# A change to a kernel

A Trainium2 kernel in Tile. Each change is traced through the code before it is run; then its result is given, and at the end why.

## The inputs

The reference program's inputs, by name, type and shape:

~~~text
x: float32 [2, 1024, 256]
cond_2048: float32 [2, 512]
cond_1024: float32 [2, 256]
mask_BxS_ik0: int32 [2, 1024]
mask_BxS_ff1: float32 [2, 1024]
L0_cond_ln_g: float32 [256]
L0_cond_ln_b: float32 [256]
L0_cond_ada_w: float32 [768, 512]
L0_cond_ada_b: float32 [768]
L0_cond_in_proj_w: float32 [1024, 256]
L0_cond_conv_w: float32 [512, 4]
L0_cond_conv_b: float32 [512]
L0_cond_x_proj_w: float32 [96, 512]
L0_cond_dt_proj_w: float32 [512, 64]
L0_cond_dt_proj_b: float32 [512]
L0_cond_A_log: float32 [512, 16]
L0_cond_D_param: float32 [512]
L0_cond_out_proj_w: float32 [256, 512]
L1_cond_norm1_g: float32 [256]
L1_cond_norm1_b: float32 [256]
L1_cond_norm2_g: float32 [256]
L1_cond_norm2_b: float32 [256]
L1_cond_Wx: float32 [512, 256]
L1_cond_bx: float32 [512]
L1_cond_Wz: float32 [512, 256]
L1_cond_bz: float32 [512]
L1_cond_Wf: float32 [256, 512]
L1_cond_bf: float32 [256]
L1_cond_Wada: float32 [768, 512]
L1_cond_bada: float32 [768]
L1_cond_Wc1: float32 [512, 512]
L1_cond_bc1: float32 [512]
L1_cond_Wc2: float32 [512, 512]
L1_cond_bc2: float32 [512]
L1_cond_Wdbc1: float32 [96, 512]
L1_cond_Wdt1: float32 [512, 64]
L1_cond_bdt1: float32 [512]
L1_cond_Alog1: float32 [512, 16]
L1_cond_Dp1: float32 [512]
L1_cond_Wdbc2: float32 [96, 512]
L1_cond_Wdt2: float32 [512, 64]
L1_cond_bdt2: float32 [512]
L1_cond_Alog2: float32 [512, 16]
L1_cond_Dp2: float32 [512]
L2_cond_norm_scale: float32 [256]
L2_cond_norm_bias: float32 [256]
L2_cond_Wq: float32 [256, 256]
L2_cond_bq: float32 [256]
L2_cond_Wk: float32 [256, 256]
L2_cond_bk: float32 [256]
L2_cond_Wv: float32 [256, 256]
L2_cond_bv: float32 [256]
L2_cond_film_emb_W: float32 [512, 512]
L2_cond_film_emb_b: float32 [512]
L2_cond_film_norm_scale: float32 [256]
L2_cond_film_norm_bias: float32 [256]
L2_cond_film_out_W: float32 [256, 256]
L2_cond_film_out_b: float32 [256]
L3_cond_norm_w: float32 [256]
L3_cond_norm_b: float32 [256]
L3_cond_q_w: float32 [256, 256]
L3_cond_q_b: float32 [256]
L3_cond_k_w: float32 [256, 256]
L3_cond_k_b: float32 [256]
L3_cond_v_w: float32 [256, 256]
L3_cond_v_b: float32 [256]
L3_cond_emb_w: float32 [512, 512]
L3_cond_emb_b: float32 [512]
L3_cond_sb_norm_w: float32 [256]
L3_cond_sb_norm_b: float32 [256]
L3_cond_out_w: float32 [256, 256]
L3_cond_out_b: float32 [256]
~~~

## The kernel

This version passes the check below. Parts that the changes do not touch are left out, as marked.

~~~python
from contextlib import ExitStack
import concourse.bass as bass
import concourse.tile as tile
from concourse import mybir
from concourse._compat import with_exitstack
from concourse.bass import ts
from concourse.bass_utils import run_bass_kernel_spmd
from concourse.masks import make_identity
F32 = mybir.dt.float32
I32 = mybir.dt.int32
AF = mybir.ActivationFunctionType
ALU = mybir.AluOpType
AX = mybir.AxisListType
B, T, D, DI, N, R = 2, 1024, 256, 512, 16, 64
H, DH = 16, 16
P = 128
NT = T // P
NS, DS = 4, 32
NK = N // NS
EPS = 1e-5
NEG = -1e30
RATES = (1750, 1750, 1000, 1100, 1250, 1250)
RATES3 = (640, 400)
_COLS = {}
_NCOLS = 0
for _name, _n in (
    ("ln_g0", 2), ("ln_b0", 2), ("ada_b0", 4), ("conv_w", 16), ("conv_b", 4),
    ("dt_b0", 4), ("D0", 4), ("Alog0", 64),
    ("n2g", 2), ("n2b", 2), ("bx", 4), ("bz", 4), ("bc1", 4), ("bc2", 4),
    ("dt_b1", 4), ("dt_b2", 4), ("D1", 4), ("D2", 4), ("Alog1", 64), ("Alog2", 64),
    ("ng2", 2), ("nb2", 2), ("bk2", 2), ("bv2", 2), ("emb_b2", 4), ("fg2", 2), ("fb2", 2),
    ("ng3", 2), ("nb3", 2), ("bq3", 4), ("bk3", 4), ("emb_b3", 4), ("fg3", 2), ("fb3", 2),
    ("mask3", 16),
):
    _COLS[_name] = (_NCOLS, _n)
    _NCOLS += _n
_ROWS = {n: i for i, n in enumerate(("bf1", "bq2", "bo2", "bv3", "bo3"))}
@with_exitstack
def kernel_body(ctx: ExitStack, tc: tile.TileContext, a: dict, out: bass.AP):
    nc = tc.nc
    const = ctx.enter_context(tc.tile_pool(name="const", bufs=1))
    wp = ctx.enter_context(tc.tile_pool(name="wp", bufs=1))
    act = ctx.enter_context(tc.tile_pool(name="act", bufs=15))
    hbp = ctx.enter_context(tc.tile_pool(name="hbp", bufs=8))
    small = ctx.enter_context(tc.tile_pool(name="small", bufs=2))
    dram = ctx.enter_context(tc.tile_pool(name="dram", bufs=1, space=bass.MemoryType.DRAM))
    home = [act]
    def abuf(shape=(P, T), dtype=F32, pool=None):
        return (pool or home[0]).tile(list(shape), dtype, tag="act", name="act_t")
    psum = []
    def wide():
        return psum[-1].tile([P, T], F32, tag="dA", name="dA_t", bufs=2)
    def bank(tag=None):
        tag = tag or mode["bank"]
        return psum[-1].tile([P, 512], F32, tag=tag, name=f"{tag}_t", bufs=banks[tag])
    banks = {"bank": 2, "ys": 2, "av": 1, "sc": 6}
    mode = {"bank": "bank", "part": False, "tail": False, "least": 640}
    def hb():
        return hbp.tile([P, T], F32, tag="hb", name="hb_t")
    def dbuf(shape, name):
        return dram.tile(list(shape), F32, tag=name, name=name)
    work, held = [0], [0]
    def mm(o, w, x, **kw):
        work[0] += x.shape[-1]
        nc.tensor.matmul(o, w, x, **kw)
    def flip(o, x):
        work[0] += P // 2
        nc.tensor.transpose(o, x, ident)
    delayed = []
    def later(slots, what):
        if mode["tail"]:
            what()
        else:
            delayed.append([slots, what])
    def flush(slots=None):
        for v in list(delayed):
            v[0] -= 1
            if slots is None or v[0] <= 0:
                delayed.remove(v)
                v[1]()
    def save(slots, to, t):
        later(slots, lambda: nc.sync.dma_start(to, t))
    cols = const.tile([P, _NCOLS], F32, tag="cols", name="cols")
    nc.sync.dma_start(cols, a["cols"])
    cT = const.tile([P, 4, B], F32, tag="cT", name="cT")
    nc.sync.dma_start(cT, a["condT"])
    mcol_i = const.tile([P, B * NT], I32, tag="mcol_i", name="mcol_i")
    nc.sync.dma_start(mcol_i, a["mask_i_cols"])
    ident = const.tile([P, P], F32, tag="ident", name="ident")
    make_identity(nc, ident)
    ones = const.tile([1, P], F32, tag="ones", name="ones")
    nc.gpsimd.memset(ones, 1.0)
    eps = const.tile([P, 1], F32, tag="eps", name="eps")
    nc.gpsimd.memset(eps, EPS)
    one = const.tile([P, 1], F32, tag="one", name="one")
    nc.gpsimd.memset(one, 1.0)
    blk = const.tile([P, P], F32, tag="blk", name="blk")
# ... lines 98 to 107 left out
    fold = const.tile([P, DS], F32, tag="fold", name="fold")
    nc.vector.tensor_reduce(fold, ident.rearrange("p (c n) -> p c n", n=NS), AX.X, ALU.add)
    keep = const.tile([P, B * NT], F32, tag="keep", name="keep")
    nc.vector.tensor_scalar(keep, mcol_i, 1.0, None, ALU.not_equal)
    def col(name, i=0, n=1):
        at, size = _COLS[name]
        assert i + n <= size
        return cols[:, at + i : at + i + n]
    def row(name):
        t = small.tile([P, D], F32, tag="row", name="row", bufs=1)
        nc.sync.dma_start(t, a["rows"][0, ts(_ROWS[name], D)].partition_broadcast(P))
        return t
    negA = []
    for i in range(3):
        t = const.tile([P, 64], F32, tag=f"negA{i}", name=f"negA{i}")
        nc.scalar.activation(t, col(f"Alog{i}", 0, 64), AF.Exp)
        nc.vector.tensor_scalar_mul(t, t, -1.0)
        negA.append(t)
    sc = const.tile([P, 4, B], F32, tag="sc", name="sc")
    nc.scalar.activation(sc, cT, AF.Silu)
    nc.scalar.preload_act_table_set("natural_log_exp_and_others")
    def small_t(shape, tag, bufs=2):
        return small.tile(list(shape), F32, tag=tag, name=tag, bufs=bufs)
    def load_k(name, width):
        tiles = []
        for k in range(4):
            t = abuf((P, width))
            nc.sync.dma_start(t, a[name][ts(k, P), :width])
            tiles.append(t)
        return tiles
    def cond_cols(w, bias, n, aff):
        o = const.tile([P, n, B], F32, tag=f"cc_{bias}", name=f"cc_{bias}")
        held[0] += 1
        ps = bank()
        for c in range(n):
            for k in range(4):
                mm(
                    ps[:, c * B : (c + 1) * B], w[k][:, ts(c, P)], sc[:, k, :],
                    start=(k == 0), stop=(k == 3),
                )
# ... lines 148 to 154 left out
    def cond_rows(w, scb, brow, at, b, name, res):
        def make():
            ps = bank()
            for k in range(4):
                mm(ps[:, :D], scb[:, k, b, :], w[k][:, at : at + D], start=(k == 0), stop=False)
            mm(ps[:, :D], ones, brow[:, at : at + D], start=False, stop=True)
            return ps
        def use(ps):
            o = const.tile([P, D], F32, tag=name, name=name)
            nc.scalar.copy(o, ps[:, :D])
            res.append(o)
        return make, use
    def affine(mod, scale_at, shift_at, g, bias, name):
        s = const.tile([P, 2, B], F32, tag=f"{name}s", name=f"{name}s")
        o = const.tile([P, 2, B], F32, tag=f"{name}o", name=f"{name}o")
        for c in range(2):
            nc.vector.tensor_scalar(
                s[:, c, :], mod[:, scale_at + c, :], 1.0, None, ALU.add
            )
            nc.vector.scalar_tensor_tensor(
                o[:, c, :], s[:, c, :], col(bias, c), mod[:, shift_at + c, :], ALU.mult, ALU.add
            )
            nc.vector.tensor_scalar(s[:, c, :], s[:, c, :], col(g, c), None, ALU.mult)
        return s, o
    def spread_cond():
        scb = abuf((P, 4, B, P))
        nc.scalar.copy(scb, sc.unsqueeze(3).to_broadcast([P, 4, B, P]))
        return scb
    cond = {"gate1": [], "s1": [], "o1": []}
    def cond_first():
        w = load_k("ada_w0", 2 * D)
        for _ in cond_cols(w, "ada_b0", 4, (2, 0, "ln_g0", "ln_b0", "aff0")):
            pass
        def gates():
            scb = spread_cond()
            brow, w = abuf((1, D)), abuf((P, 4, D))
            nc.sync.dma_start(brow, a["ada_row0"][:, 2 * D :])
            nc.sync.dma_start(
                w, a["ada_w0"][:, 2 * D :].rearrange("(k p) m -> p k m", p=P)
            )
# ... lines 195 to 203 left out
    def cond_later():
        scb = spread_cond()
        brow = abuf((1, 3 * D))
        nc.sync.dma_start(brow, a["ada_row1"])
        w = load_k("ada_w1", 3 * D)
        g1 = abuf((P, 2, D))
        nc.sync.dma_start(g1[:, 0, :], a["norm1_g"].partition_broadcast(P))
        nc.sync.dma_start(g1[:, 1, :], a["norm1_b"].partition_broadcast(P))
        yield 5 * T
        made = []
# ... lines 214 to 220 left out
        for b in range(B):
# ... lines 222 to 226 left out
            nc.gpsimd.tensor_tensor(s, s, g1[:, 0, :], ALU.mult)
            cond["s1"].append(s)
            cond["o1"].append(o)
            yield
    def cond_last():
        for i in (2, 3):
            w = load_k(f"emb_w{i}", 2 * D)
            yield 4 * T
            yield from cond_cols(
                w, f"emb_b{i}", 4, (0, 2, f"fg{i}", f"fb{i}", f"aff{i}")
            )
            yield
    def weight(name, k, width, at=0, k0=0, slots=0, tag=None):
        t = wp.tile(
            [P, k, width], F32, tag=tag or f"w{k * width}", name=f"w_{name}",
            bufs=4 if tag is None and k * width == 1024 else 1,
        )
        src = a[name].rearrange("(k p) m -> p k m", p=P)[:, k0 : k0 + k, at : at + width]
        if slots:
            save(slots, t, src)
        else:
            nc.sync.dma_start(t, src)
        return t
    def weight64(name, slots=0):
        t = wp.tile([R, DI], F32, tag="dt", name=f"w_{name}")
        if slots:
            save(slots, t, a[name])
        else:
            nc.sync.dma_start(t, a[name])
        return t
    def positions(src, i):
        return src[ts(i, 512), :].rearrange("(t p) d -> p t d", p=P)
    def pipe(*pairs):
        waiting = []
        for make, use in pairs:
            if len(waiting) == banks["bank"]:
                last = waiting.pop(0)
                last[0](last[1])
                held[0] -= 1
                if mode["part"]:
                    yield
            waiting.append((use, make()))
            held[0] += 1
            yield
        for use, ps in waiting:
            use(ps)
            held[0] -= 1
            yield
    def stats(src, mv):
        for j in range(4):
            st = small_t((P, 6), "st", 4)
            nc.vector.bn_stats(st, src[:, j, :])
            nc.vector.bn_aggr(mv[:, j, :], st)
    def root(mv):
        r = small_t((P, mv.shape[1]), "rstd", 4)
        nc.scalar.activation(r, mv[:, :, 1], AF.Ln, bias=eps)
        nc.scalar.activation(r, r, AF.Exp, scale=-0.5)
        return r
    def refine(mv, r):
        q = small_t((P, mv.shape[1]), "newt", 4)
        nc.vector.scalar_tensor_tensor(q, mv[:, :, 1], EPS, r, ALU.add, ALU.mult)
        nc.vector.tensor_tensor(q, q, r, ALU.mult)
        nc.vector.tensor_scalar(q, q, -0.5, 1.5, ALU.mult, ALU.add)
        nc.vector.tensor_tensor(r, r, q, ALU.mult)
        nc.vector.scalar_tensor_tensor(q, mv[:, :, 0], -1.0, r, ALU.mult, ALU.mult)
        return q
    def scaled(src, r, q):
        o = abuf((P, 4, D))
        for j in range(4):
            nc.scalar.activation(
                o[:, j, :], src[:, j, :], AF.Identity,
                bias=q[:, j : j + 1], scale=r[:, j : j + 1],
            )
        return o
    def normed(src, res):
        mv = small_t((P, 4 * len(src), 2), "mv", 4)
        for i, t in enumerate(src):
            stats(t, mv[:, ts(i, 4), :])
            yield
        r = root(mv)
        yield mode["least"] * 3 // 2
        q = refine(mv, r)
        yield
        for i, t in enumerate(src):
            res.append(scaled(t, r[:, ts(i, 4)], q[:, ts(i, 4)]))
            yield
    def silu(t):
        nc.scalar.activation(t, t, AF.Silu)
        nc.scalar.preload_act_table_set("natural_log_exp_and_others")
    def channels(src, dst, func, scale, bias, halves=(0, 1)):
        def turn(i, c):
            ps = bank()
            for j in range(4):
                flip(ps[:, ts(j, P)], src[halves.index(i)][:, j, ts(c, P)])
            return ps
        def take(i, c, ps):
            nc.scalar.activation(
                dst[c][:, ts(i, 512)], ps, AF.Identity, bias=bias(c), scale=scale(c)
            )
# ... lines 326 to 334 left out
    def project(w, src, m, ch, ps=None):
        ps = bank() if ps is None else ps
        n = len(src)
        for k in range(n):
            mm(
                ps, w[k // 2][:, k % 2, ts(m, P)], src[k][:, ts(ch, 512)],
                start=(k == 0), stop=(k == n - 1),
            )
        return ps
    def projected(w, src, func, bias, res, keep=True, to=None, count=None):
        def take(m, ch, ps):
            if ch == 0:
                res.append(abuf())
            kw = {} if bias is None else {"bias": bias(m)}
            nc.scalar.activation(res[-1][:, ts(ch, 512)], ps, AF.Identity, **kw)
        def leave(m):
            if func is AF.Silu:
                silu(res[-1])
            if to is not None:
                save(2, to[ts(m, P), :], res[-1])
            if not keep:
                res.pop()
            if count is not None:
                later(2, lambda: count.append(m))
        def ended(m, ch, ps):
            take(m, ch, ps)
            held[0] -= 1
            if ch == 1:
                if func is AF.Silu:
                    yield
                leave(m)
                yield
        waiting = []
        for m in range(4):
            for ch in range(2):
                if len(waiting) == banks["bank"]:
                    yield from ended(*waiting.pop(0))
                waiting.append((m, ch, project(w, src, m, ch)))
                held[0] += 1
                yield
        for v in waiting:
            yield from ended(*v)
    def by_position(w, src, t2, bias=None):
        ps = bank().rearrange("p (t d) -> p t d", t=2)
        n = len(src)
        for i in range(2):
            for k in range(n):
                mm(
                    ps[:, i, :], src[k][:, ts(2 * t2 + i, P)], w[:, k, :],
                    start=(k == 0), stop=(bias is None and k == n - 1),
                )
            if bias is not None:
                mm(ps[:, i, :], ones, bias[0:1, :], start=False, stop=True)
        return ps
    def twice(v, n=2):
        return v.unsqueeze(1).to_broadcast([P, n, D])
    def diag(v, name=None, out=None):
        t = small_t((P, P), name) if out is None else out
        nc.scalar.activation(t, ident, AF.Identity, scale=v)
        return t
    def ssm_inputs(key, u, w_xp, w_dt, dt_b, st):
        dbl = abuf((R + 2 * N, T))
        def low(ch):
            ps = bank()
            for k in range(4):
                mm(
                    ps[: R + 2 * N, :], w_xp[:, k, :], u[k][:, ts(ch, 512)],
                    start=(k == 0), stop=(k == 3),
                )
            return ps
        def take(ch, ps):
            nc.scalar.copy(dbl[:, ts(ch, 512)], ps[: R + 2 * N, :])
# ... lines 407 to 423 left out
        def high(d, ch):
            held[0] += 1
            ps = bank()
            mm(ps, w_dt[:, ts(d, P)], dbl[:R, ts(ch, 512)], start=True, stop=True)
            return ps
        def parts(d, ch, ps, dt, dtu):
            held[0] -= 1
            nc.scalar.activation(dt[:, ts(ch, 512)], ps, AF.Abs, bias=col(dt_b, d))
            if key == "00" and d == 0:
                nc.vector.tensor_scalar(
                    dtu[:, ts(ch, 512)], ps, col(dt_b, d), 0.0, ALU.add, ALU.max
                )
            else:
                nc.scalar.activation(dtu[:, ts(ch, 512)], ps, AF.Relu, bias=col(dt_b, d))
        def both(d, o, x, y, op):
            if key == "00" and d == 0:
                nc.vector.tensor_tensor(o[:, :512], x[:, :512], y[:, :512], op)
                nc.gpsimd.tensor_tensor(o[:, 512:], x[:, 512:], y[:, 512:], op)
            else:
                nc.gpsimd.tensor_tensor(o, x, y, op)
# ... lines 444 to 466 left out
    def layer0(b, st):
# ... lines 468 to 486 left out
        def smooth(m):
            nc.scalar.activation(u[m], u[m], AF.Silu)
            save(2, st["u"][ts(m, P), :], u[m])
# ... lines 490 to 508 left out
        for m in range(4 if b else 0):
# ... lines 510 to 512 left out
            def conv(ch):
                ps = bank()
                for j in range(4):
                    lag = j if ch == 0 else 0
                    mm(
                        ps[:, lag:], dg[3 - j], xin[:, 512 * ch + lag - j : 512 * ch + 512 - j],
                        start=(j == 0), stop=(j == 3),
                    )
                return ps
            def shifted(ch, ps):
                nc.scalar.activation(t[:, ts(ch, 512)], ps, AF.Identity, bias=col("conv_b", m))
# ... lines 524 to 530 left out
            save(2, st["u"][ts(m, P), :], t)
            u.append(t)
        yield from ssm_inputs(f"0{b}", u, w_xp, w_dt, "dt_b0", st)
        yield from projected(
            w_in[1:], xn, AF.Silu, None, [], False, st["g"], st["gates"]
        )
    def layer1(b, st1, st2):
        mz = []
        xn = []
        def way(i):
            return [weight(f"c{i}_w", 2, DI, 0, k) for k in (0, 2)]
        def one_way(i, st, wz):
            w_xp, w_dt = weight(f"xp_w{i}", 4, R + 2 * N, slots=2), weight64(f"dt_w{i}", 2)
            st["u"] = dbuf((DI, T), f"u{i}{b}")
            z = []
            yield from projected(
                wz, mz, AF.Identity, lambda m: col(f"bc{i}", m), z, True, st["u"]
            )
            yield from ssm_inputs(f"{i}{b}", z, w_xp, w_dt, f"dt_b{i}", st)
        def first():
            xt = yield from halves_of(x_of[1][b])
            w_z, w_x = [[weight("xz_w", 2, DI, at)] for at in (DI, 0)]
            st1["x"] = dbuf((T, D), f"x1{b}")
            skip = []
            yield from normed(xt, skip)
            for v in skip:
                nc.vector.tensor_tensor(v, v, twice(cond["s1"][b], 4), ALU.mult)
                nc.gpsimd.tensor_tensor(v, v, twice(cond["o1"][b], 4), ALU.add)
                yield
            o = []
            yield from normed(skip, o)
            for i, v in enumerate(skip):
                nc.gpsimd.tensor_tensor(v, v, twice(cond["gate1"][b], 4), ALU.mult)
                nc.gpsimd.tensor_tensor(xt[i], xt[i], v, ALU.add)
                save(3, positions(st1["x"], i), xt[i])
                yield
            xn.extend(abuf() for _ in range(2))
            yield from channels(
                o, xn, AF.Identity, lambda c: col("n2g", c), lambda c: col("n2b", c)
            )
            yield from projected(
                w_z, xn, AF.Identity, lambda m: col("bz", m), mz
            )
            wz1 = way(1)
            st2["g"] = dbuf((DI, T), f"g1{b}")
            yield from projected(
                w_x, xn, AF.Silu, lambda m: col("bx", m), [], False, st2["g"], st2["gates"]
            )
            wz2.append(way(2))
            yield from one_way(1, st1, wz1)
        def second():
            yield from one_way(2, st2, wz2[0])
        wz2 = []
        return first(), second()
    def load_src(src, bias, halves=(0, 1)):
        far = bias is not None and mode["tail"]
        xt = [abuf((P, 4, D)) for _ in halves]
        for i, t in zip(halves, xt):
            nc.sync.dma_start(t, positions(src, i))
            if far:
                nc.gpsimd.tensor_tensor(t, t, twice(bias, 4), ALU.add)
        return xt, None if far else bias
    def residual(y, w, xt, bias, dst, t2s=range(NT // 2)):
        def use(t2, ps):
            xr = xt[(t2 - t2s[0]) // 2][:, ts(t2 % 2, 2), :]
            nc.vector.tensor_tensor(xr, xr, ps, ALU.add)
            if dst is not None:
                save(2, dst[ts(t2, 2 * P), :].rearrange("(t p) d -> p t d", p=P), xr)
        return pipe(*(
            (lambda t2=t2: by_position(w, y, t2, bias), lambda ps, t2=t2: use(t2, ps))
            for t2 in t2s
        ))
    x_of = {n: [[] for _ in range(B)] for n in (1, 2, 3)}
    class Behind:
        def __init__(self):
            self.queue = []
            self.soon = []
            self.credit = 0
        def add(self, *steps):
            self.queue.extend(steps)
        def first(self, steps, slots):
            self.soon.append([slots, steps])
        def step(self):
            while self.queue or self.soon:
                if self.soon and self.soon[0][0] <= 0 and (held[0] == 0 or not self.queue):
                    self.queue.insert(0, self.soon.pop(0)[1])
                if not self.queue:
                    return 0
                at = work[0]
                try:
                    least = next(self.queue[0])
                    return max(work[0] - at, least or mode["least"])
                except StopIteration:
                    self.queue.pop(0)
            return 0
        def slot(self, columns):
            flush(1)
            for v in self.soon:
                v[0] -= 1
            self.credit = min(self.credit + columns, 2 * T)
            while (self.queue or self.soon) and self.credit > 0:
                cost = self.step()
                if not cost:
                    break
                self.credit -= cost
        def until(self, done):
            while not done():
                if delayed:
                    flush()
                    continue
                for v in self.soon:
                    v[0] = 0
                assert self.queue or self.soon
                self.step()
    behind = Behind()
    class Scan:
        def __init__(self, key, nA, Dp, rev, gate, add=None):
            self.st = {"key": key, "have": [], "gates": []}
            self.nA, self.Dp, self.rev, self.gate, self.add = nA, Dp, rev, gate, add
            self.bc = [[None] * NK, [None] * NK]
            self.sp, self.ys, self.rest = {}, {}, {}
        def load_bc(self, k):
            for w in range(2):
                t = bcp.tile([P, T], F32, tag="bc", name="bc")
                at = w * N + k * NS
                nc.sync.dma_start(
                    t,
                    self.st["bc"][at : at + NS, :].unsqueeze(0).to_broadcast([DS, NS, T]),
                )
                self.bc[w][k] = t
        def load_spread(self, c, w):
            behind.until(lambda: len(self.st["have"]) > c // 4)
            t = spread.tile([P, T], F32, tag=f"sp{w}", name=f"sp{w}")
            nc.sync.dma_start(
                t,
                self.st["dt"][w, c * DS : (c + 1) * DS, :]
                .unsqueeze(1).to_broadcast([DS, NS, T]),
            )
            self.sp[c, w] = t
        def load_rest(self, d):
            srcs = {"u": self.st["u"]}
            if self.add is not None:
                srcs["y"] = self.add.st["y"]
            self.rest[d] = {"D": diag(col(self.Dp, d), "dgD")}
            for key, src in srcs.items():
                t = fin.tile([P, T], F32, tag=f"f{key}", name=f"f{key}")
                nc.sync.dma_start(t, src[ts(d, P), :])
                self.rest[d][key] = t
        def halves(self, dram_t, d, cp):
            return [dram_t[d * P + 64 * cp : d * P + 64 * cp + 64, ts(ch, 512)] for ch in range(2)]
        def load_gate(self, d, cp):
            if self.gate:
                behind.until(lambda: len(self.st["gates"]) > d)
                t = fin.tile([P, 512], F32, tag="fg", name="fg")
                for ch, src in enumerate(self.halves(self.st["g"], d, cp)):
                    nc.sync.dma_start(t[ts(ch, 64), :], src)
                self.rest[d]["g"] = t
        def decay(self, c, k):
            dA = wide()
            at = c * NK + k
            nc.scalar.activation(dA, self.sp[c, 0], AF.Exp, scale=self.nA[:, at : at + 1])
            return dA
        def inputs(self, c, k):
            e = hb()
            nc.gpsimd.tensor_tensor(e, self.sp[c, 1], self.bc[0][k], ALU.mult)
            return e
        def tile(self, c, k, dA, e):
            far = k % 2 == 1 and c % 2 == 0
            h = e if far else dA
            if self.rev:
                nc.vector.tensor_tensor_scan(
                    h[:, ::-1], dA[:, ::-1], e[:, ::-1], 0.0, ALU.mult, ALU.add
                )
            else:
                nc.vector.tensor_tensor_scan(h, dA, e, 0.0, ALU.mult, ALU.add)
            if far:
                return lambda: nc.gpsimd.tensor_tensor(e, h, self.bc[1][k], ALU.mult)
            nc.vector.tensor_tensor(e, h, self.bc[1][k], ALU.mult)
        def begin(self, d, cp):
            self.ys[d, cp] = bank("ys")
            rest = self.rest[d]
            r = ts(cp, 64)
            for ch in range(2):
                o = self.ys[d, cp][ts(ch, 64), :]
                nc.tensor.matmul(
                    o, rest["D"][r, r], rest["u"][r, ts(ch, 512)], start=True, stop=False
                )
                if self.add is not None:
                    nc.tensor.matmul(
                        o, ident[r, r], rest["y"][r, ts(ch, 512)], start=False, stop=False
                    )
        def fold(self, d, cp, k, es):
            for ch in range(2):
                for j, e in enumerate(es):
                    at = 64 * ch + DS * j
                    nc.tensor.matmul(
                        self.ys[d, cp][at : at + DS, :], fold, e[:, ts(ch, 512)],
                        start=False, stop=(k == NK - 1),
                    )
        def finish(self, d, cp):
            t = yp.tile([P, 512], F32, tag="y", name="y")
            if self.gate:
                nc.vector.tensor_tensor(t, self.ys[d, cp], self.rest[d]["g"], ALU.mult)
            else:
                nc.scalar.copy(t, self.ys[d, cp])
            if "y" not in self.st:
                self.st["y"] = dbuf((DI, T), f"y_{self.st['key']}")
            for ch, dst in enumerate(self.halves(self.st["y"], d, cp)):
                save(1, dst, t[ts(ch, 64), :])
    def chain(scans, rates, early, mid, after):
        pairs = [
            (i, d, cp, k)
            for i in range(len(scans)) for d in range(4) for cp in range(2) for k in range(NK)
        ]
        made = {"decay": {}, "inputs": {}}
        def ahead(n, kind):
            if n < 2 * len(pairs):
                i, d, cp, k = pairs[n // 2]
                made[kind][n] = getattr(scans[i], kind)(4 * d + 2 * cp + n % 2, k)
        def fold(p):
            i, d, cp, k = pairs[p]
            if k == 0:
                scans[i].begin(d, cp)
            scans[i].fold(d, cp, k, [made["inputs"].pop(2 * p + j) for j in range(2)])
        def following(p):
            q = p - pairs[p][3] + NK
            if q < len(pairs):
                i, d, cp, _ = pairs[q]
                return scans[i], 4 * d + 2 * cp
# ... lines 760 to 773 left out
        for p, (i, d, cp, k) in enumerate(pairs):
# ... lines 775 to 794 left out
            ended = pairs[p - 3][:3] if p > 2 and k == 2 else None
            if ended and not scans[ended[0]].gate:
                scans[ended[0]].finish(*ended[1:])
            rest = s.tile(4 * d + 2 * cp, k, made["decay"].pop(2 * p), made["inputs"][2 * p])
# ... lines 799 to 805 left out
            ahead(2 * p + 2, "decay")
            if k == 2 and nxt:
                nxt[0].load_spread(nxt[1] + 1, 0)
            ahead(2 * p + 4, "inputs")
            if rest:
                rest()
            if k == 1 and nxt:
                nxt[0].load_spread(nxt[1] + 1, 1)
            behind.slot(rates[i])
            s.tile(4 * d + 2 * cp + 1, k, made["decay"].pop(2 * p + 1), made["inputs"][2 * p + 1])
            if final and i + 1 < len(scans):
                scans[i + 1].load_bc(k)
        fold(len(pairs) - 1)
        scans[-1].finish(3, 1)
        flush()
    def stylize(b, y, aff, w_o, bias, src, dst, halves=(0, 1), to=None):
# ... lines 822 to 832 left out
        )
        if to is not None:
            to.extend(xt)
    def halves_of(there):
        while not there:
            yield 2 * T
        return list(there)
    def normed_channels(there, g, bias, xn, then=lambda: None):
        xb = yield from halves_of(there)
        o = []
        yield from normed(xb, o)
        then()
        xn.extend(abuf() for _ in range(2))
        yield from channels(o, xn, AF.Identity, lambda c: col(g, c), lambda c: col(bias, c))
    def layer2(b, src, dst):
        w_qk, w_vo = [weight("w2", 2, 2 * D, 2 * i * D) for i in range(2)]
        w_k = [w_qk[:, :, D:]]
        mneg_i, mneg = abuf((P, T), I32), abuf()
        nc.sync.dma_start(mneg_i, a["mask_i"][b].partition_broadcast(P))
        xn = []
        yield from normed_channels(x_of[2][b], "ng2", "nb2", xn)
        nc.vector.tensor_scalar(mneg, mneg_i, 1.0, NEG, ALU.is_equal, ALU.mult)
        kp = [abuf((P, 4, D)) for _ in range(2)]
        for c in range(2):
            kT = abuf()
            def masked(ch, ps):
                nc.vector.scalar_tensor_tensor(
                    kT[:, ts(ch, 512)], ps, col("bk2", c), mneg[:, ts(ch, 512)],
                    ALU.add, ALU.add,
                )
# ... lines 863 to 866 left out
            mx = small_t((P, 1), "kmx")
            nc.vector.tensor_reduce(mx, kT, AX.X, ALU.max, negate=True)
            yield
            sm = small_t((P, 1), "ksm")
# ... lines 871 to 877 left out
            def turned(i):
                ps = bank()
                for j in range(4):
                    flip(ps[:, ts(j, P)], kT[:, ts(4 * i + j, P)])
                return ps
            def put(i, ps):
                nc.scalar.copy(kp[i][:, :, ts(c, P)], ps.rearrange("p (t d) -> p t d", t=4))
# ... lines 885 to 888 left out
        def kept(t2, ps):
            for i in range(2):
                t = 2 * t2 + i
                nc.vector.tensor_scalar(
                    vp[t // 4][:, t % 4, :], ps[:, i, :],
                    keep[:, b * NT + t : b * NT + t + 1], None, ALU.mult,
                )
        yield from pipe(*(
            (lambda t2=t2: by_position(w_vo[:, :, 0:D], xn, t2),
             lambda ps, t2=t2: kept(t2, ps))
            for t2 in range(NT // 2)
        ))
        r_bq2 = row("bq2")
        qT = [abuf() for _ in range(2)]
        rq = small.tile([P, NT, H], F32, tag="rq", name="rq", bufs=1)
        for t2 in range(NT // 2):
            ps = by_position(w_qk[:, :, 0:D], xn, t2)
            held[0] += 1
            yield
            pv = ps.rearrange("p t (h e) -> p (t h) e", e=DH)
            mx = small_t((P, 2 * H), "qmx")
            nc.vector.tensor_tensor(ps, ps, twice(r_bq2), ALU.add)
            nc.vector.tensor_reduce(mx, pv, AX.X, ALU.max)
            q = small_t((P, 2, D), "t2", 1)
            qv = q.rearrange("p t (h e) -> p (t h) e", e=DH)
            nc.vector.tensor_tensor(
                qv, pv, mx.unsqueeze(2).to_broadcast([P, 2 * H, DH]), ALU.subtract
            )
            held[0] -= 1
            yield
            nc.scalar.activation(q, q, AF.Exp)
            yield mode["least"] * 3 // 2
            ps = bank()
            for c in range(2):
                for i in range(2):
                    flip(ps[:, ts(2 * c + i, P)], q[:, i, ts(c, P)])
            rv = rq[:, ts(t2, 2), :].rearrange("p t h -> p (t h)")
            held[0] += 1
            nc.vector.tensor_reduce(rv, qv, AX.X, ALU.add)
            nc.vector.reciprocal(rv, rv)
            yield
            for c in range(2):
                nc.scalar.copy(qT[c][:, ts(t2, 256)], ps[:, ts(c, 256)])
            held[0] -= 1
            yield
        at = small.tile([P, 2, P], F32, tag="at", name="at", bufs=1)
        def inner(c):
            ps = bank()
            for t in range(NT):
                mm(
                    ps[:, :P], vp[t // 4][:, t % 4, ts(c, P)], kp[t // 4][:, t % 4, ts(c, P)],
                    start=(t == 0), stop=(t == NT - 1),
                )
            return ps
        yield from pipe(*(
            (lambda c=c: inner(c),
# ... lines 945 to 950 left out
        def outer(t2):
            ps = bank()
            for i in range(2):
                for c in range(2):
                    mm(
                        ps[:, ts(2 * i + c, P)], qT[c][:, ts(2 * t2 + i, P)], at[:, c, :],
                        start=True, stop=True,
                    )
            return ps
        def divided(t2, ps):
            nc.vector.tensor_tensor(
                y[t2 // 2][:, ts(t2 % 2, 2), :].rearrange("p t (h e) -> p (t h) e", e=DH),
                ps.rearrange("p (h e) -> p h e", e=DH),
                rq[:, ts(t2, 2), :].rearrange("p t h -> p (t h)").unsqueeze(2)
                .to_broadcast([P, 2 * H, DH]),
                ALU.mult,
            )
# ... lines 968 to 972 left out
    def layer3(b, st):
# ... lines 974 to 978 left out
        def zeros():
            for _ in range(NT // 2):
                v = abuf((P, 2, H, 32))
                nc.gpsimd.memset(v, 0.0)
                nc.gpsimd.memset(v[:, :, :, DH : DH + 1], 1.0)
                vs.append(v)
        yield from normed_channels(x_of[3][b], "ng3", "nb3", xn, zeros)
        mrow = abuf((4, T))
        nc.sync.dma_start(mrow, a["mask_f"][b].partition_broadcast(4))
        def masked(t2, ps):
            nc.vector.tensor_tensor(ps, ps, twice(r_bv3), ALU.add)
            for i in range(2):
                nc.scalar.activation(
                    vs[t2][:, i, :, 0:DH], ps[:, i, :].rearrange("p (h e) -> p h e", e=DH),
                    AF.Identity, scale=col("mask3", b * NT + 2 * t2 + i),
                )
            st["v"].append(vs[t2])
        yield from pipe(*(
            (lambda t2=t2: by_position(w_v, xn, t2),
             lambda ps, t2=t2: masked(t2, ps))
            for t2 in range(NT // 2)
        ))
        nc.vector.tensor_scalar(mrow, mrow, 1.0, 1e6, ALU.subtract, ALU.mult)
        for g in range(4):
            qa, ka = [abuf(pool=act if b else None) for _ in range(2)]
            def put(o, ch, bias, ps):
                nc.scalar.activation(o[:, ts(ch, 512)], ps, AF.Identity, bias=bias)
            yield from pipe(
                *((lambda ch=ch: project(w_q, xn, g, ch),
                   lambda ps, ch=ch: put(qa, ch, col("bq3", g), ps)) for ch in range(2)),
                *((lambda ch=ch: project(w_k, xn, g, ch),
                   lambda ps, ch=ch: put(ka, ch, col("bk3", g), ps)) for ch in range(2)),
            )
            save(2, ka[DH + 1 :: 32, :], mrow)
            later(2, lambda v=(qa, ka): st["qk"].append(v))
            yield
    def last(b, st, src, i):
        w_o = weight("vo_w3", 2, D, D)
        y = [abuf((P, 4, D))]
        def turn(t):
            ps = bank()
            for g in range(4):
                flip(ps[:, ts(g, P)], st["y"][g][:, ts(t, P)])
            return ps
        def divide(t, ps):
            pv = ps.rearrange("p (h e) -> p h e", e=32)
            rs = small_t((P, H, 1), "rs")
            nc.vector.reciprocal(rs, pv[:, :, DH : DH + 1])
            nc.vector.tensor_tensor(
                y[0][:, t % 4, :].rearrange("p (h e) -> p h e", e=DH),
                pv[:, :, 0:DH], rs.to_broadcast([P, H, DH]), ALU.mult,
            )
        yield from pipe(*(
            (lambda t=t: turn(t), lambda ps, t=t: divide(t, ps))
            for t in range(4 * i, 4 * i + 4)
        ))
        yield from stylize(b, y, "aff3", w_o, row("bo3"), src, out[b], (i,))
    def attention(sts, done):
        groups = [(b, g) for b in range(B) for g in range(4)]
        mx, mh = {}, {}
        def qk(n):
            b, g = groups[n]
            behind.until(lambda: len(sts[b]["qk"]) > g)
            return sts[b]["qk"][g]
        def score(n, step, j, top):
            qa, ka = qk(n)
            r = slice(32 * j, 32 * j + 32)
            at, wide_at = divmod(step, 2) if top else divmod(step, NT)[::-1]
            w, x = (qa, ka) if top else (ka, qa)
            ps = bank("sc")
            nc.tensor.matmul(
                ps, w[r, ts(at, P)], x[r, ts(wide_at, 512)], start=True, stop=True
            )
            return ps
        def top(n, step, j, ps):
            t, ch = divmod(step, 2)
            if n not in mh:
                mh[n] = small.tile([P, NT, 2, 4], F32, tag="mh", name="mh", bufs=2)
            nc.vector.tensor_reduce(mh[n][:, t, ch, j : j + 1], ps, AX.X, ALU.max)
        def maxima(n, half):
            h = slice(4 * half, 4 * half + 4)
            nc.vector.tensor_tensor(
                tops.rearrange("p t (j i) -> p t j i", i=32)[:, :, :, DH],
                mh[n][:, h, 0, :], mh[n][:, h, 1, :], ALU.max,
            )
            yield
            ps = bank("sc")
            for t in range(4):
                flip(ps[:, ts(t, P)], tops[:, t, :])
            yield
            qa = qk(n)[0]
            nc.vector.tensor_tensor(
                qa[:, ts(half, 512)], qa[:, ts(half, 512)], ps, ALU.subtract
# ... lines 1072 to 1074 left out
        nc.gpsimd.memset(tops, 0.0)
        def sums(part, n, step, es):
            b, g = groups[n]
            ch, t = divmod(step, NT)
            if t == 0 and part == 0:
                sums.av = bank("av")
            for j in range(4):
                at = (j % 2) * 512 + part * 256
                nc.tensor.matmul(
                    sums.av[32 * j : 32 * j + 32, ts(part, 256)],
                    sts[b]["v"][t // 2][:, t % 2, 4 * g + j, :], es[j // 2][:, at : at + 256],
                    start=(t == 0 and part == 0), stop=(t == NT - 1 and part == 1),
                )
            if t == NT - 1 and part == 1:
                if ch == 0:
                    sts[b]["y"].append(abuf())
                nc.vector.tensor_copy(sts[b]["y"][-1][:, ts(ch, 512)], sums.av)
        late = None
        half1 = None
        for n in range(-1, len(groups)):
            has_e, has_m = n >= 0, n + 1 < len(groups)
            rate = RATES3[max(n, 0) // 4]
            half0 = None
            for step in range(2 * NT):
                if half1 is not None:
                    next(half1)
                if step == 9 and has_m:
                    half0 = maxima(n + 1, 0)
                if half0 is not None and step < 12:
                    next(half0)
                es = [hb() for _ in range(2)] if has_e else None
                for part in range(2):
                    e = [2 * part, 2 * part + 1]
                    m = [2 - 2 * part, 3 - 2 * part]
                    if not has_m:
                        e, m = (range(4), []) if part == 0 else ([], [])
                    if not has_e:
                        e, m = ([], range(4)) if part == 0 else ([], [])
                    made = []
                    for i in range(4):
                        for js, kind in ((e, False), (m, True)):
                            if i < len(js):
                                ps = score(n + 1 if kind else n, step, js[i], kind)
                                made.append((kind, js[i], ps))
                    for kind, j, ps in made:
                        if kind:
                            top(n + 1, step, j, ps)
                        else:
                            nc.scalar.activation(
                                es[j // 2][:, ts(j % 2, 512)], ps, AF.Exp
                            )
                    if late is not None:
                        sums(part, *late)
                        if part == 1 and late[0] % 4 == 3 and late[1] == NT - 1:
                            done(late[0] // 4, 0)
                        if part == 1:
                            late = None
                    behind.slot(rate)
                if has_e:
                    late = (n, step, es)
                if step == 2:
                    half1 = None
            if has_m:
                half1 = maxima(n + 1, 1)
            if n in (3, 7):
                for part in range(2):
                    sums(part, *late)
                late = None
                done(n // 4, 1)
        mode.update(bank="sc", part=False)
        while behind.queue or behind.soon:
            behind.slot(2 * T)
    x2 = [dbuf((T, D), f"x2{b}") for b in range(B)]
    x3 = [dbuf((T, D), f"x3{b}") for b in range(B)]
    ctx.enter_context(tc.manual_schedule())
    sts = [{"v": [], "qk": [], "y": []} for _ in range(B)]
    with ExitStack() as s:
        bcp, spread, fin, yp = [
            s.enter_context(tc.tile_pool(name=n, bufs=k))
            for n, k in (("bcp", 8), ("spread", 3), ("fin", 1), ("yp", 2))
        ]
        psum.append(s.enter_context(tc.tile_pool(name="psS", bufs=1, space=bass.MemoryType.PSUM)))
        s00 = Scan("00", negA[0], "D0", False, True)
        s01 = Scan("01", negA[0], "D0", False, True)
        s10 = Scan("10", negA[1], "D1", False, False)
        s20 = Scan("20", negA[2], "D2", True, True, s10)
        s11 = Scan("11", negA[1], "D1", False, False)
        s21 = Scan("21", negA[2], "D2", True, True, s11)
        p00, p01 = layer0(0, s00.st), layer0(1, s01.st)
        p10, p20 = layer1(0, s10.st, s20.st)
        p11, p21 = layer1(1, s11.st, s21.st)
        class Closing:
            def __init__(self, name, gate, b, st, src, dst, n, bias=None):
                self.name, self.gate, self.b, self.st = name, gate, b, st
                self.src, self.dst, self.n, self.bias = src, dst, n, bias
            def early(self):
                gate = cond[self.gate][self.b]
                self.w = weight(self.name, 4, D, tag="wout")
                self.row = self.bias and row(self.bias)
                nc.gpsimd.tensor_tensor(self.w, self.w, twice(gate, 4), ALU.mult)
                if self.bias:
                    nc.gpsimd.tensor_tensor(self.row, self.row, gate, ALU.mult)
            def mid(self):
                self.y = [abuf() for _ in range(4)]
                for d in range(3):
                    nc.sync.dma_start(self.y[d], self.st["y"][ts(d, P), :])
                self.res = load_src(self.src(), self.row)
            def after(self):
                there = []
                def load():
                    nc.sync.dma_start(self.y[3], self.st["y"][3 * P :, :])
                    there.append(1)
                def steps():
                    while not there:
                        yield 2 * T
                    yield from residual(self.y, self.w, *self.res, self.dst)
                    x_of[self.n][self.b].extend(self.res[0])
                later(3, load)
                behind.first(steps(), 5)
        outs = [
            Closing("out_w0", "gate0", b, s0.st, lambda b=b: a["x"][b], None, 1)
            for b, s0 in enumerate((s00, s01))
        ] + [
            Closing("f_w", "gate1", b, s2.st, lambda s1=s1: s1.st["x"], x2[b], 2, "bf1")
            for b, (s1, s2) in enumerate(((s10, s20), (s11, s21)))
        ]
        behind.add(p00)
        for _ in range(7):
            behind.step()
        behind.add(
            cond_first(), cond_later(), p01, p10, p20, cond_last(), p11, p21,
            layer2(0, x2[0], x3[0]), layer3(0, sts[0]),
        )
        chain(
            [s00, s01, s10, s20, s11, s21],
            RATES,
            *zip(*[*(
                (o.early, o.mid, o.after) if o else (lambda: None,) * 3
                for o in (outs[0], outs[1], None, outs[2], None)
            ), (outs[3].early, lambda: None, lambda: None)]),
        )
        behind.until(lambda: len(sts[0]["qk"]) == 4)
    home[0] = ctx.enter_context(tc.tile_pool(name="act2", bufs=17))
    psum.append(ctx.enter_context(tc.tile_pool(name="psA", bufs=1, space=bass.MemoryType.PSUM)))
    banks["bank"] = 1
    mode.update(part=True, tail=True, least=320)
    outs[3].mid()
    outs[3].after()
    def done(b, half):
        behind.add(last(b, sts[b], x3[b], half))
    behind.add(layer2(1, x2[1], x3[1]), layer3(1, sts[1]))
    attention(sts, done)
def _layout(i):
    import numpy as np
    f = {k: np.asarray(v) for k, v in i.items()}
    def cols(v):
        return v.reshape(-1, P).T
    def cols2(v):
        return v.reshape(-1, P, v.shape[1]).transpose(1, 0, 2).reshape(P, -1)
    def states(v):
        o = v.reshape(DI // DS, DS, NK, NS).transpose(1, 3, 0, 2)
        return o.reshape(P, -1)
    def heads(v, const_at=None):
        o = np.zeros((*v.shape[:-1], H, 32), v.dtype)
        o[..., :DH] = v.reshape(*v.shape[:-1], H, DH)
        if const_at is not None:
            o[..., const_at] = 1.0
        return o.reshape(*v.shape[:-1], H * 32)
# ... lines 1243 to 1293 left out
def kernel(**inputs):
    import concourse.bacc as bacc
    nc = bacc.Bacc("TRN2", target_bir_lowering=False, num_devices=1)
    arrays = _layout(inputs)
    aps = {
        k: nc.dram_tensor(f"in_{k}", v.shape, mybir.dt.from_np(v.dtype), kind="ExternalInput").ap()
        for k, v in arrays.items()
    }
    out = nc.dram_tensor("out", (B, T, D), F32, kind="ExternalOutput").ap()
# ... lines 1303 to 1307 left out
~~~

## The check

Each version is built for the chip and then run in the instruction-level simulator with its race detector on. The run must end, and the outputs must be finite and agree with the reference within bounds. A version can fail by a data race, a semaphore race, a deadlock, NaN or inf, wrong values, a read of memory that it has not written, or a refusal by the build. The simulator fills memory that was never written with NaN and refuses most reads of bytes that still belong to an earlier tile. Tile gives a tile its slot at its first write; tiles of one tag take their slots in the order in which the code first writes them, while other ready work may be reordered; a deadlock over slots is found when the kernel is built. The race detector takes semaphore waits and drains, with what follows from them, as order. Queue order serves between TensorE's matmuls and transposes, except in the row-tile case below; on another engine it does not order a compute instruction's write after an earlier compute instruction's read, whatever the distance. It also counts as data races, when nothing orders them, two engines on one PSUM bank and 32-partition quadrant, reads included; two matmuls from different row tiles of one tiling mode into one bank and quadrant; and two Pool instructions in which different Q7 cores both read or both write the same 16 partitions, the cores being counted from each operand's start partition. A wait on an engine's compute instruction covers its earlier compute instructions. Most reads of SBUF or PSUM bytes last written under another tensor's name are refused, padding included.

## Change 1, to the kernel above

~~~diff
--- before.py
+++ after.py
@@ -20,7 +20,6 @@
 EPS = 1e-5
 NEG = -1e30
 RATES = (1750, 1750, 1000, 1100, 1250, 1250)
-RATES3 = (640, 400)
 _COLS = {}
 _NCOLS = 0
 for _name, _n in (
@@ -54,7 +53,7 @@
         tag = tag or mode["bank"]
         return psum[-1].tile([P, 512], F32, tag=tag, name=f"{tag}_t", bufs=banks[tag])
     banks = {"bank": 2, "ys": 2, "av": 1, "sc": 6}
-    mode = {"bank": "bank", "part": False, "tail": False, "least": 640}
+    mode = {"bank": "bank", "tail": False, "least": 640}
     def hb():
         return hbp.tile([P, T], F32, tag="hb", name="hb_t")
     def dbuf(shape, name):
@@ -257,14 +256,17 @@
     def positions(src, i):
         return src[ts(i, 512), :].rearrange("(t p) d -> p t d", p=P)
     def pipe(*pairs):
+        if mode["tail"]:
+            for make, use in pairs:
+                use(make())
+                yield
+            return
         waiting = []
         for make, use in pairs:
             if len(waiting) == banks["bank"]:
                 last = waiting.pop(0)
                 last[0](last[1])
                 held[0] -= 1
-                if mode["part"]:
-                    yield
             waiting.append((use, make()))
             held[0] += 1
             yield
@@ -627,6 +629,10 @@
             flush(1)
             for v in self.soon:
                 v[0] -= 1
+            if mode["tail"]:
+                for _ in range(columns):
+                    self.step()
+                return
             self.credit = min(self.credit + columns, 2 * T)
             while (self.queue or self.soon) and self.credit > 0:
                 cost = self.step()
@@ -904,7 +910,8 @@
         for t2 in range(NT // 2):
             ps = by_position(w_qk[:, :, 0:D], xn, t2)
             held[0] += 1
-            yield
+            if not mode["tail"]:
+                yield
             pv = ps.rearrange("p t (h e) -> p (t h) e", e=DH)
             mx = small_t((P, 2 * H), "qmx")
             nc.vector.tensor_tensor(ps, ps, twice(r_bq2), ALU.add)
@@ -926,7 +933,8 @@
             held[0] += 1
             nc.vector.tensor_reduce(rv, qv, AX.X, ALU.add)
             nc.vector.reciprocal(rv, rv)
-            yield
+            if not mode["tail"]:
+                yield
             for c in range(2):
                 nc.scalar.copy(qT[c][:, ts(t2, 256)], ps[:, ts(c, 256)])
             held[0] -= 1
@@ -1000,6 +1008,8 @@
         ))
         nc.vector.tensor_scalar(mrow, mrow, 1.0, 1e6, ALU.subtract, ALU.mult)
         for g in range(4):
+            while b and st["n"] < g:
+                yield
             qa, ka = [abuf(pool=act if b else None) for _ in range(2)]
             def put(o, ch, bias, ps):
                 nc.scalar.activation(o[:, ts(ch, 512)], ps, AF.Identity, bias=bias)
@@ -1093,7 +1103,7 @@
         half1 = None
         for n in range(-1, len(groups)):
             has_e, has_m = n >= 0, n + 1 < len(groups)
-            rate = RATES3[max(n, 0) // 4]
+            sts[1]["n"] = n
             half0 = None
             for step in range(2 * NT):
                 if half1 is not None:
@@ -1129,7 +1139,7 @@
                             done(late[0] // 4, 0)
                         if part == 1:
                             late = None
-                    behind.slot(rate)
+                    behind.slot(1)
                 if has_e:
                     late = (n, step, es)
                 if step == 2:
@@ -1141,9 +1151,9 @@
                     sums(part, *late)
                 late = None
                 done(n // 4, 1)
-        mode.update(bank="sc", part=False)
+        mode["bank"] = "sc"
         while behind.queue or behind.soon:
-            behind.slot(2 * T)
+            behind.slot(1)
     x2 = [dbuf((T, D), f"x2{b}") for b in range(B)]
     x3 = [dbuf((T, D), f"x3{b}") for b in range(B)]
     ctx.enter_context(tc.manual_schedule())
@@ -1167,6 +1177,7 @@
             def __init__(self, name, gate, b, st, src, dst, n, bias=None):
                 self.name, self.gate, self.b, self.st = name, gate, b, st
                 self.src, self.dst, self.n, self.bias = src, dst, n, bias
+                self.last = n == 2 and b == 1
             def early(self):
                 gate = cond[self.gate][self.b]
                 self.w = weight(self.name, 4, D, tag="wout")
@@ -1175,14 +1186,24 @@
                 if self.bias:
                     nc.gpsimd.tensor_tensor(self.row, self.row, gate, ALU.mult)
             def mid(self):
-                self.y = [abuf() for _ in range(4)]
-                for d in range(3):
+                if self.last:
+                    behind.until(lambda: len(sts[0]["qk"]) == 4)
+                self.y = [abuf() for _ in range(2 if self.last else 3)]
+                for d in range(len(self.y)):
                     nc.sync.dma_start(self.y[d], self.st["y"][ts(d, P), :])
+                if not self.last:
+                    self.rest()
+            def rest(self):
+                for d in range(len(self.y), 4):
+                    self.y.append(abuf())
+                    if self.last:
+                        nc.sync.dma_start(self.y[d], self.st["y"][ts(d, P), :])
                 self.res = load_src(self.src(), self.row)
             def after(self):
                 there = []
                 def load():
-                    nc.sync.dma_start(self.y[3], self.st["y"][3 * P :, :])
+                    if not self.last:
+                        nc.sync.dma_start(self.y[3], self.st["y"][3 * P :, :])
                     there.append(1)
                 def steps():
                     while not there:
@@ -1190,7 +1211,7 @@
                     yield from residual(self.y, self.w, *self.res, self.dst)
                     x_of[self.n][self.b].extend(self.res[0])
                 later(3, load)
-                behind.first(steps(), 5)
+                behind.first(steps(), 7 if self.last else 5)
         outs = [
             Closing("out_w0", "gate0", b, s0.st, lambda b=b: a["x"][b], None, 1)
             for b, s0 in enumerate((s00, s01))
@@ -1211,14 +1232,14 @@
             *zip(*[*(
                 (o.early, o.mid, o.after) if o else (lambda: None,) * 3
                 for o in (outs[0], outs[1], None, outs[2], None)
-            ), (outs[3].early, lambda: None, lambda: None)]),
+            ), (outs[3].early, outs[3].mid, lambda: None)]),
         )
         behind.until(lambda: len(sts[0]["qk"]) == 4)
     home[0] = ctx.enter_context(tc.tile_pool(name="act2", bufs=17))
     psum.append(ctx.enter_context(tc.tile_pool(name="psA", bufs=1, space=bass.MemoryType.PSUM)))
     banks["bank"] = 1
-    mode.update(part=True, tail=True, least=320)
-    outs[3].mid()
+    mode["tail"] = True
+    outs[3].rest()
     outs[3].after()
     def done(b, half):
         behind.add(last(b, sts[b], x3[b], half))
~~~

### Trace

1. Hunks in order.
- `RATES3` is deleted; `mode` loses `part`.
- `pipe` in tail: `use(make())`, one yield per pair, no `held` (PSUM tag `bank`).
- `Behind.slot` in tail: `columns` calls of `step`, no credit.
- layer2 q loop: two yields are dropped in tail.
- layer3: group `g` of batch 1 waits while `st["n"] < g` (tag `act`, pool `act`).
- attention: sets `sts[1]["n"] = n`; `slot(1)` replaces the rates; the drain loop also uses `slot(1)`.
- `Closing`: `last` flag; `mid` split into `mid` and `rest`; for outs[3] two y tiles come from `act` inside the chain, two y tiles plus `res` from `act2`; `load` skips y[3]; 7 slots instead of 5.
- chain receives `outs[3].mid`; the tail calls `rest`, then `after`.

2. Names. Does anything still read `RATES3` or `mode["part"]`? Their printed readers are all edited. `least` stays 640, which only feeds returned costs; tail `slot` ignores costs. `sts[1]["n"]` is read in layer3(1). That generator is added after the chain, and the first step in tail comes from a `slot` or `until` inside attention's loop. The assignment stands at the head of trip n = -1, before any score. No KeyError.

3. Tail `pipe` with `banks["bank"] = 1`. First trip: `make` takes the one bank and writes it, `use` reads it, then the yield. The middle and last trips are the same, so no bank is open across a yield. q loop in tail: `by_position` fills bank A; the add, reduce and subtract read it; yield; Exp on SBUF `q`; yield; a new `bank()` is flipped into and copied to qT. The second bank's first write follows the last read of the first. The `sc` and `av` tags are separate: 1 + 1 + 6 = 8 banks. Closed: each pair of uses of one bank has its reader emitted before the next writer, which Tile tracks.

4. `held`. Tail `pipe` leaves it alone; in the q loop +1 and -1 balance around each part. The soon entry needs `held[0] == 0`, which holds at yields outside those parts. Its counter of 7 falls once per slot. Meanwhile layer2(1) issues its weights and mask loads, then spins in `halves_of`. After seven slots `steps()` goes to the front, residual runs four pairs, and `x_of[2][1]` is filled. Closed.

5. Can the new `while b and st["n"] < g` spin for ever inside `behind.until`? The first request for batch 1 is `qk(4)`, made from trip n = 3 as n + 1. It needs more than 0 entries, and g = 0 passes since 3 >= 0. `qk(5)` at n = 4, `qk(6)` at n = 5 and `qk(7)` at n = 6 need g = 1, 2, 3, all allowed from n = 3. During n = -1, 0, 1, 2 only `slot(1)` steps the generator, and a blocked step returns at once. `last` entries queue behind layer3, which ends by n = 6 at the latest. Closed.

6. Slots of `act` (15) in the tail. At handover batch 0 holds 4 `v` and 8 `qk` tiles, 12, and outs[3] holds y[0], y[1], 14. Residual comes before layer3(1) in the queue, so both y tiles have their last reader before any first write of batch 1's q/k pairs. Group g = 0: 12 + 2 = 14, and `tops` makes 15. Group g = 1 at n >= 1: all scores of group 0 are emitted, so 4 + 6 + 4 = 14, and `tops` makes 15. Group g = 3 at n >= 3: 4 + 2 + 8 = 14, and `tops` makes 15. Scores and maxima at trip n touch only groups n and n + 1; `late` sums touch `v` and `es`. Each first write finds a slot whose last reader is already emitted.

7. Slots inside the chain, in the new `mid`. `behind.until(... == 4)` runs the rest of layer2(0) and layer3(0) before `self.y` is written. The peak in layer3(0) at g = 3 is v 4 + qk 8 + xn 2 + mrow 1 = 15, and y is not written yet. When four qk entries exist, mrow's last save and the xn reads are issued, leaving 12; two y make 14. Creating four y there would exceed 15, and the code creates two. Could the forced drain need chain output still to come? `x_of[2][0]` comes from outs[2], closed before; layer2(0) fills x_of[3][0] through `to`. The place of the `mid` call is left out, but `until` also flushes delayed work, and its stop condition depends on nothing of scan 5.

8. Tag `row`, bufs 1. outs[3].early writes `row("bf1")`, held until `load_src` in tail. A `row()` by layer2(0) or layer3(0) after early would need that slot. Does moving `until` create one? Everything forced in `mid` was formerly forced after the chain, also before the `load_src` that reads bf1, so such a call would form the same cycle there; the version that builds therefore has none between. What precedes early is unaltered: other Closings issue the same writes (three y loads, then res, y[3] later), and the chain's credit rule is unchanged. Closed. Rows in tail (bq2, bo2, bv3, bo3) are taken in sequential generators after `rest` has read bf1.

9. Data in y. `mid` reads rows 0..255 of `st["y"]`, d = 0 and 1. The other scans' `mid` reads d = 0..2 at the same call, so d = 0, 1 are saved by then if the last scan's call has the same place; that line is left out. If `mid` came before `st["y"]` exists, even the unchanged outs would fail. `rest` reads rows 256..511 after `finish(3, 1)` and `flush()`. y[3] is loaded in `rest` and only `there.append` runs in `load`. For the others `rest` makes y[3] unwritten and `load` fills it before `steps`. Each tile has a writer before residual reads it. The omitted chain lines might skip `mid` for scan 5; then `rest` would find no `self.y`. `early` is served for i = 5, and `mid` precedes the scan's last rows, so a call is indicated.

10. Slots of `act2` (17). The start is y 2 + res 2 = 4, less than the former 6. Layer2(1) holds about mneg_i, mneg, xn 2, kp 2, vp 2, qT 2, kT 1, later y 2 and xt 2. During its slow phases attention adds up to one y per group. While layer3(1) waits for n = 3: v 4 + xn 2 + mrow 1 + y up to 4 = 11. Its normed phase: v 4 + xb 2 + o 2 + xn 2 + few y, about 13. Later v 4 + y1 4 + y0 4 = 12 plus the small half-sized working set of `last`: y 1, xt 1, o 1, two channels, still 17 at the most, and y0 frees as `last(0, ...)` proceeds. How slow is the pace? Trips -1 to 2 give 4 x 16 x 2 = 128 slots against about 60 steps for layer2 and 30 before layer3's first group. Closed with some margin, stylize being partly unseen.

11. Weighing. Values keep their formulas; only emission order and tile homes change. The riskiest new access is the pair of `act` y tiles written within the chain, closed by the `until` before them and by the `range(2 ...)`. Second is the batch 1 q/k pair, closed by `st["n"] < g`. The residue is the unseen call of `mid` and stylize's slots, either of which would end as a build failure. The forecast is a pass.

Verdict before the run: it passes the check (chance of passing: 82 in 100).

### Result

The version passed the check. It also gave the right result on a Trainium2 chip.

## Why change 1 passed

A near version deadlocked:

~~~text
DeadlockException: Deadlock detected!
Tile act_t_9006 (needed by I-9011, InstActivation from kernel.py::1013) is waiting for a slot of tag 'act' of pool 'act' (bufs=15); all of that tag's slots are held by act_t_6294, act_t_6297, act_t_6300, act_t_6303, act_t_6588, act_t_6589, act_t_6664, act_t_6665, act_t_6890, act_t_8683, act_t_8684, act_t_8788, act_t_8789, act_t_8900, act_t_8901.
Tile bank_t_9028 (needed by I-9029, InstMatmult from kernel.py::64) is waiting for a slot of tag 'bank' of pool 'psA' (bufs=1); all of that tag's slots are held by bank_t_9008.
If the tiles on a line above must be live at the same time, raise bufs= for their tag or give some of them another tag.
[cut]
~~~

From that version to this one:

~~~diff
--- before.py
+++ after.py
@@ -1009,4 +1009,6 @@
         nc.vector.tensor_scalar(mrow, mrow, 1.0, 1e6, ALU.subtract, ALU.mult)
         for g in range(4):
+            while b and st["n"] < g:
+                yield
             qa, ka = [abuf(pool=act if b else None) for _ in range(2)]
             def put(o, ch, bias, ps):
@@ -1102,4 +1104,5 @@
         for n in range(-1, len(groups)):
             has_e, has_m = n >= 0, n + 1 < len(groups)
+            sts[1]["n"] = n
             half0 = None
             for step in range(2 * NT):
~~~

The place that decides is pool `act` (15 slots) in the tail, where batch 1's q/k pairs reuse slots of batch 0's pairs. Batch 0 keeps 4 `v` tiles and up to 8 q/k tiles. `while b and st["n"] < g` together with `sts[1]["n"] = n` allows pair g only from trip g on. That gives 12 + 2 = 14, 4 + 6 + 4 = 14, 4 + 4 + 6 = 14 and 4 + 2 + 8 = 14 for g = 0 to 3, and `tops`, which also holds a slot of pool `act`, makes each 15. Every slot reused from a batch 0 pair had its last score emitted in an earlier trip; pair 0 takes the slots of the two y tiles, whose last readers are the residual's matmuls.

The near version lacks only those lines. Its message lists 15 holders and one more tile, `act_t_9006`, wanted by an activation. The last six holders are likely batch 1's pairs 0 to 2, and `act_t_9006` the first tile of pair 3. Four early tiles are likely `v`, and four more likely batch 0's pairs 2 and 3. With those still live, pair 3 makes 4 + 4 + 8 = 16 even without `act_t_6890`; with it the holders are 4 + 4 + 1 + 6 = 15, so already the first tile of pair 3 waits. ScalarE then waits in `put`, while batch 0's remaining score matmuls, which read those pairs and must run before the slots are free, are likely emitted later. `bank_t_9008` is likely the projection that this activation must read, so the next matmul waits too. What `act_t_6890` is cannot be read from the message. The slot counts come from the code, the two waits from the message, which is cut; that they close a cycle through the later scores is inferred.

The trace in hindsight. The forecast was right. Step 6 decided it, with step 5 showing that the new loop cannot spin for ever: `qk(4)` to `qk(7)` are requested from trips 3 to 6. Recounted from the code, step 6's 14, which `tops` makes 15, holds for every group and still fits, and the `act_t_6890` in the near version's message is likely `tops`; step 7's 15 and 14 hold, and so do step 10's 128 slots. Step 7 and step 9 rested on the left-out call of `mid`, step 8 partly on left-out `row` calls, and step 10 on an estimated pace and unseen `stylize` slots. The passing build and run settle those doubts for this version: `mid` is called in time, and neither `row` nor `act2` deadlocks.

To carry over. When a background generator takes slots from a pool that the main loop is still draining, count the live tiles at each trip at which it may allocate. Check that a gate ties each allocation to a trip whose earlier readers are already emitted, and that the gate opens before anything must wait for the result.
